# A change to a kernel

A Trainium2 kernel in raw Bass. Each change is traced through the code before it is run; then its result is given, and at the end why.

## The inputs

From the reference program:

~~~python
kernel_name = 'mk_decoder_postln_d1_seqx_r2_e0f250'
~~~

The reference program's inputs, by name, type and shape:

~~~text
x: float32 [8, 512, 512]
ctx_1024: float32 [8, 512, 512]
L0_attn_decay_logit: float32 [512]
L0_attn_W: float32 [512, 512]
L0_attn_b: float32 [512]
L0_attn_conv_w: float32 [512, 1, 5]
L0_attn_conv_b: float32 [512]
L0_xattn_igate_w: float32 [8, 1536]
L0_xattn_igate_b: float32 [8]
L0_xattn_fgate_w: float32 [8, 1536]
L0_xattn_fgate_b: float32 [8]
L0_xattn_ln_scale: float32 [512]
L0_ffn_r1_w: float32 [256, 518]
L0_ffn_r1_b: float32 [256]
L0_ffn_r2_w: float32 [32, 256]
L0_ffn_w_up: float32 [32, 2048, 512]
L0_ffn_w_down: float32 [32, 512, 1024]
L0_ffn_a_up: float32 [16, 256, 512]
L0_ffn_a_down: float32 [16, 512, 128]
~~~

## The kernel

This version passes the check below. Parts that the changes do not touch are left out, as marked.

~~~python
from contextlib import ExitStack
import concourse.bass as bass
# ... lines 3 to 8 stand in the diff
ACT = mybir.ActivationFunctionType
AX = mybir.AxisListType
P = 128
NB, T, D = 8, 512, 512
C = D // P
TB = T // P
NT = NB * TB
TAPS, PAD = 5, 2
NH, DH = 8, 64
NE, NG = 32, 16
# ... lines 19 to 22 left out
CAP = int(1.25 * NB * T / NE)
CAP2 = CAP - P
NTOK = NB * T
NSTAT = 6
GATE = 40
GROW = 72
NP = NH // 2
VW = DH + 1
# ... lines 31 to 37 left out
class Batch:
    def __init__(self, t, off):
        self.t, self.off, self.slot = t, off, off % 2
# ... lines 41 to 47 left out
    def landed(self, dmas=1):
        fixed = 16 * dmas * (self.off // 2 + 1)
        return fixed if isinstance(self.t, int) else self.t * (8 * dmas) + fixed
class Steps:
    def __init__(self, sem, names, lead=0):
        self.sem, self.names, self.lead, self.next = sem, names, lead, 0
        self.index = {n: i for i, n in enumerate(names)}
    def __call__(self, name):
        assert self.names[self.next] == name, (name, self.names[self.next])
        self.next = (self.next + 1) % len(self.names)
        return self.sem
    def at(self, name, b):
        per = len(self.names)
        return self.sem, b.line(per, self.lead * per + self.index[name] + 1)
    def start(self, eng):
        if self.lead:
            eng.sem_inc(self.sem, self.lead * len(self.names))
class Room:
    def __init__(self, arena, size, used=0):
        self.arena, self.size, self.used = arena, size, used
    def take(self, *shape, dt=F32):
# ... lines 69 to 75 stand in the diff
        if dt != F32:
            v = v.bitcast(dt)
        if len(shape) == 2:
            v = v.rearrange("p (a b) -> p a b", a=shape[0])
        if len(shape) == 3:
            v = v.rearrange("p (a b c) -> p a b c", a=shape[0], b=shape[1])
        return v
def run_pipeline(step):
    for n in range(NB + 2):
        step(Batch(0, n), a=n < NB, s=1 <= n <= NB, r=n >= 2, x1=n + 1 < NB, x2=n + 2 < NB)
# ... lines 86 to 94 left out
def decoder_kernel(nc, xT_d, kT_d, v_d, decay_d, WT_d, b_d, cw_d, cb_d, wi_d, wf_d, ib_d, fb_d, ln_d,
                   r1x_d, r1s_d, r1b_d, r2_d, wup_d, wdn_d, aup_d, adn_d, out_d):
    x2_d = nc.dram_tensor("x2_rows", (NTOK + CAP, D), F32, kind="Internal").ap()
    acc_d = nc.dram_tensor("acc_rows", (NTOK + CAP, D), F32, kind="Internal").ap()
    x2_q, acc_q = (t.rearrange("n (g d) -> (n g) d", g=C) for t in (x2_d, acc_d))
    ctx = ExitStack()
    with ctx:
        def sem(name):
            return ctx.enter_context(nc.semaphore(name))
        every = {e: [] for e in ("tensor", "vector", "scalar", "pool")}
        def steps(name, names, lead=3):
            p = Steps(sem(name), names, lead)
            every[name.split("_")[-1]].append(p)
            return p
# ... lines 109 to 114 left out
        ROOM = 51520
        arena = ctx.enter_context(nc.sbuf_tensor("arena", [P, ROOM], F32))
# ... lines 117 to 121 left out
        ident = keep.take(P)
# ... lines 123 to 126 left out
        w_all = keep.take(NT, 2)
        e_all = keep.take(NT, 2)
        tid_l = keep.take(2 * NE)
        w_l = keep.take(2 * NE)
        quarter = keep.take(1)
        idx_l = keep.take(2 * NE, dt=I32)
        iota_e = keep.take(NE)
        idx_g = [keep.take(2, dt=I32) for _ in range(2)]
        idx_s = [keep.take(2, dt=I32) for _ in range(2)]
        room = Room(arena, ROOM)
# ... lines 137 to 157 left out
        xT = room.take(C, T + 2 * PAD)
        ST = room.take(C, T)
        cv = room.take(C, T)
        x1 = [room.take(TB, D) for _ in range(2)]
        qT = [room.take(C, T) for _ in range(2)]
        kT = [room.take(C, T) for _ in range(2)]
        qs = [room.take(INT) for _ in range(2)]
        va = [room.take(TB, NH * VW + PVN - VW) for _ in range(2)]
        Dm = [room.take(2 * T) for _ in range(2)]
        vw = room.take(TB - 1, NH, VW)
        St = room.take(TB - 1, NP, VW)
        x2 = [room.take(TB, D) for _ in range(2)]
        x2T = room.take(C, T)
        raw = x2T.rearrange("p c t -> p (c t)").rearrange("p (a d) -> p a d", a=TB)
        hg = room.take(RM, T)
        wgv = hg[:, 0, 0:C * 32].rearrange("p (c g) -> p c g", c=C)
# ... lines 174 to 179 stand in the diff
        Fr = [room.take(INT, dt=BF16) for _ in range(2)]
        Ff = g_rel.rearrange("p a t -> p (a t)")
        Fm = room.take(INT, dt=BF16)
        gm = room.take(T)
        bfs = [room.take(T, dt=BF16) for _ in range(2)]
        gcol = [room.take(TB, NH) for _ in range(2)]
        en = [room.take(TB, NH) for _ in range(2)]
# ... lines 187 to 209 left out
        pr = room.take(TB, NE)
# ... lines 211 to 213 left out
        oh0 = room.take(TB, NE)
        oh1 = room.take(TB, NE)
        wsum = room.take(TB)
        Wb = bank[0:2]
        Tb = bank[2]
        Bb = bank[3]
# ... lines 220 to 225 left out
        st_x2 = [sem(f"st_x2_{i}") for i in range(2)]
        st_acc = [sem(f"st_acc{i}") for i in range(2)]
# ... lines 228 to 243 left out
        ga_a = steps("gate_scalar", ["parts", "ig", "abs", "relu", "exp", "log", "hi", "m0", "mid", "F", "Fhi", "gcol", "en", "w", "Fm", "Fmid"])
        ga_v = steps("gate_vector", ["cum", "g", "max", "neg", "r1", "lo", "Fr", "Flo"])
# ... lines 246 to 262 left out
        ro_v = steps("router_vector", ["above", "cnt", "extr0", "extr1", "msq", "var", "stats",
                                       "lmax", "lsub"])
        so_v = steps("softmax_vector", ["lsum", "lrec", "prob", "top", "at",
                                       "sum2", "rec2", "oh", "ohs", "save"])
        ro_p = steps("router_pool", ["clamp", "std", "l2"])
        b0 = Batch(0, 0)
        bl = Batch(0, NB - 1)
        xc = xT[:, :, PAD:PAD + T]
        room2 = Room(arena, ROOM)
        wu = [room2.take(C, 2 * INTER) for _ in range(2)]
        wd = [room2.take(J, D) for _ in range(2)]
        au = [room2.take(C, 2 * AINT) for _ in range(2)]
        ad = [room2.take(D) for _ in range(2)]
        late = room2.used
        scT = room2.take(NT // 4, P)
        cmpb = room2.take(NT // 4, P)
        scH = room2.take(NT // 4 * P, dt=BF16)
# ... lines 280 to 307 stand in the diff
        sg = [room3.take(CAP) for _ in range(2)]
        hact = room3.take(J + 1, CAP)
        yy = [room3.take(D + P) for _ in range(2)]
        room4 = Room(arena, ROOM)
        fin = [room4.take(TB, D) for _ in range(NB)]
        ln_st = [room4.take(TB, 6) for _ in range(2)]
        ln_mv = [room4.take(TB, 2) for _ in range(2)]
        ln_rs = [room4.take(TB) for _ in range(2)]
# ... lines 316 to 321 left out
        ld_ad = [sem(f"ld_adown{i}") for i in range(2)]
        ld_g = [sem(f"gathered{i}") for i in range(2)]
        st_y = sem("scattered")
        NSEL = MAXBIT + 1
# ... lines 326 to 340 stand in the diff
        up_v = steps("up_vector", [f"mul{j}" for j in range(J + 1)], 2)
        xr_t = steps("rowsin_tensor", ["x0", "x1"], 2)
        xr_a = steps("rowsin_scalar", ["x0", "x1"], 2)
        yr_t = steps("rowsout_tensor", ["y0", "y1"], 2)
# ... lines 345 to 347 left out
        ld_f = [sem(f"ld_fin{i}") for i in range(NB)]
# ... lines 349 to 355 left out
        def _(sp):
            for done in st_x2 + st_acc:
                sp.sem_inc(done, 16)
            def load_x(b):
                sp.wait_ge(*re_v.at(f"tap{TAPS - 2}_{C - 1}", b - 1))
# ... lines 361 to 367 left out
            def store_x2(b):
                sp.wait_ge(*n3_a.at(f"out{TB - 1}", b))
                for rows, done in ((x2_d, st_x2), (acc_d, st_acc)):
                    dst = rows[0:NTOK].rearrange("(n a p) d -> n p a d", a=TB, p=P)[b.line(1)]
                    sp.dma_start(dst, x2[b.slot]).then_inc(done[b.slot], 16)
# ... lines 373 to 379 left out
            for dst, src in ((a_dec, decay_d), (cw, cw_d), (cb, cb_d), (rb, b_d)):
                sp.dma_start(dst, src).then_inc(ld_first, 16)
# ... lines 382 to 384 left out
            for dst, src in ((wgq[:, :, 0:NH], wi_d[:, 0:C]), (wgk[:, :, 0:NH], wi_d[:, C:2 * C]),
# ... lines 386 to 389 left out
                sp.dma_start(dst, src).then_inc(ld_c, 16)
            for rows in (x2_d, acc_d):
                sp.dma_start(rows[NTOK:NTOK + P], zeros).then_inc(st_dum, 16)
                sp.dma_start(rows[NTOK + P:], zeros[0:CAP2]).then_inc(st_dum, 16)
# ... lines 394 to 396 left out
            sp.wait_ge(*so_v.at("save", bl))
            sp.wait_ge(*ro_t.at("lg", bl))
            for done in st_x2 + st_acc:
                sp.wait_ge(done, 16 * NB // 2 + 16)
# ... lines 401 to 416 left out
            for b in range(NB):
                src = acc_d[0:NTOK].rearrange("(n a p) d -> n p a d", a=TB, p=P)[b]
                sp.dma_start(fin[b], src).then_inc(ld_f[b], 16)
# ... lines 420 to 422 left out
            sp.wait_ge(st_f, 16 * NB)
        @block.tensor
        def _(pe):
            start(pe, "tensor")
            pe.wait_ge(ld_c, 16 * NCONST)
            pe.wait_ge(*cs_p.at("iota", b0))
            pe.wait_ge(*cs_v.at("gkv", b0))
            def broadcast_max(b, h):
                if h == 0:
                    pe.wait_ge(*ga_v.at("lo", b))
                    pe.wait_ge(*ga_a.at("mid", b))
# ... lines 434 to 439 left out
                pe.matmul(Bb[:, :], sel[:, h, :], bfs[b.slot], start=False, stop=True).then_inc(bc_t(f"bc{h}"), 1)
            def broadcast_decay(b, j):
# ... lines 442 to 445 left out
                pe.wait_ge(*ga_v.at("Flo", b))
                pe.wait_ge(*ga_a.at("Fmid", b))
                pe.matmul(Bb[:, 0:INT], selF[0:GROW, j, :], Fr[b.slot][0:GROW, :], start=True, stop=True)\
                    .then_inc(fb_t(f"f{j}"), 1)
            def retention(b, tb):
                pe.wait_ge(*re_v.at(f"tap{TAPS - 2}_{C - 1}", b))
# ... lines 452 to 458 left out
                rows = slice(tb * P, (tb + 1) * P)
# ... lines 460 to 487 left out
            def gates_sum(b):
                pe.wait_ge(*ga_a.at("parts", b))
                pe.matmul(Tb[0:GATE, :], gsum, gpart, start=True, stop=True).then_inc(ga_t("gates"), 1)
            def gate_columns(b):
                pe.wait_ge(*ga_v.at("neg", b))
# ... lines 493 to 497 left out
                m.then_inc(ga_t("cols"), 1)
            def state(b):
                pe.wait_ge(*ga_a.at("w", b))
                pe.wait_ge(*ga_v.at("Flo", b))
                pe.wait_ge(*ga_a.at("Fmid", b))
# ... lines 503 to 507 left out
                for q in range(TB - 1):
# ... lines 509 to 511 left out
                    for h in range(NH):
                        half = slice(h % 2 * DH, h % 2 * DH + DH)
# ... lines 514 to 516 left out
            def scores(b, j):
# ... lines 518 to 521 left out
                for tb in range(TB):
                    rows = slice(tb * P, (tb + 1) * P)
                    for r in range(2):
                        half = slice(r * DH, (r + 1) * DH)
# ... lines 526 to 528 left out
            def values(b, j):
# ... lines 530 to 546 left out
                for q in range(TB - 1):
                    for r in range(2):
                        half = slice(r * DH, (r + 1) * DH)
# ... lines 550 to 553 left out
            def router_in(b, before, tiles):
                for tb in tiles:
# ... lines 556 to 561 left out
                    else:
                        pe.wait_ge(*ro_a.at("lg", b - 1))
                        pe.wait_ge(*st_a.at("S0", bl))
                        pe.wait_ge(*st_v.at("S1", bl))
# ... lines 566 to 568 left out
            def router_stats(b, before):
                pe.wait_ge(*ro_v.at("stats", b))
                pe.wait_ge(*ro_p.at("l2", b))
                if before:
                    pe.wait_ge(*ga_a.at("relu", b + 2))
                else:
                    pe.wait_ge(*st_v.at("S2", bl))
# ... lines 576 to 661 left out
            pe.wait_ge(*so_v.at("save", bl))
            for half in range(2):
                for k in range(4):
                    m = pe.transpose(Wb[half][:, k * P:(k + 1) * P], sc_all[:, half * 4 + k, :], ident)
                m.then_inc(se_t(f"scT{half}"), 1)
# ... lines 667 to 675 stand in the diff
            pe.wait_ge(*se_v.at("masked", b0))
            for half in range(2):
                for k in range(4):
# ... lines 679 to 696 stand in the diff
                    pe.wait_ge(*xr_a.at(f"x{k}", e - 1))
                    for c in range(C * k, C + k):
                        at = c % C * P
                        m = pe.transpose(Xb[k][:, at:at + P], xg[e.slot][:, c * P:(c + 1) * P], ident)
                    m.then_inc(xr_t(f"x{k}"), 1)
            def up(e, j):
# ... lines 703 to 712 left out
                for g in range(2):
                    for c in range(C):
                        w = wu[e.slot][:, c, g * INTER + j * P:g * INTER + (j + 1) * P] if j < J else \
                            au[e.slot][:, c, g * AINT:(g + 1) * AINT]
                        m = pe.matmul(u[:, g * CAP:(g + 1) * CAP], w, xeT[:, c, :], start=(c == 0), stop=(c == C - 1))
# ... lines 718 to 742 left out
        def _(act):
# ... lines 744 to 755 left out
            def raw_rows(b, tb):
# ... lines 757 to 759 left out
                act.activation(raw[:, tb, :], Wb[tb % 2][:, :], ACT.Copy).then_inc(n1_a(f"raw{tb}"), 1)
# ... lines 761 to 787 left out
            def gates_0(b):
                act.wait_ge(*ga_t.at("parts", b))
                act.activation(gpart, Tb[:, :], ACT.Copy).then_inc(ga_a("parts"), 1)
            def gates_1(b):
                act.wait_ge(*ga_v.at("lo", b - 1))
                act.wait_ge(*ga_t.at("gates", b))
                act.activation(g_ig[0:NH], Tb[0:NH, :], ACT.Identity, bias=gbias[0:NH]).then_inc(ga_a("ig"), 1)
                act.activation(g_ab[0:NH], Tb[32:GATE, :], ACT.Abs, bias=gbias[32:GATE]).then_inc(ga_a("abs"), 1)
                act.activation(g_rl[0:NH], Tb[32:GATE, :], ACT.Relu, scale=-1.0, bias=nbias[32:GATE])\
                    .then_inc(ga_a("relu"), 1)
                act.wait_ge(*ga_a.at("abs", b))
                act.activation(g_ab[0:NH], g_ab[0:NH], ACT.Exp, scale=-1.0).then_inc(ga_a("exp"), 1)
                act.wait_ge(*ga_a.at("exp", b))
                act.activation(g_ab[0:NH], g_ab[0:NH], ACT.Ln, bias=1.0).then_inc(ga_a("log"), 1)
            def gates_3(b):
                act.wait_ge(*ga_v.at("max", b))
                act.wait_ge(*ga_v.at("Flo", b - 1))
                act.wait_ge(*bc_t.at(f"bc{NH - 1}", b - 2))
                act.activation(bfs[b.slot][0:NH], g_m[0:NH], ACT.Copy, scale=-1.0).then_inc(ga_a("hi"), 1)
            def gates_4(b):
                act.wait_ge(*ga_v.at("r1", b))
                act.activation(g_m0[0:NH], g_r[0:NH], ACT.Copy).then_inc(ga_a("m0"), 1)
                act.activation(bfs[b.slot][32:GATE], g_r[0:NH], ACT.Copy).then_inc(ga_a("mid"), 1)
            def gates_f(b):
                act.wait_ge(*ga_p.at("fromend", b))
                act.wait_ge(*fb_t.at(f"f{NP - 1}", b - 2))
                act.activation(Ff[0:NH], Ff[0:NH], ACT.Exp, scale=-1.0).then_inc(ga_a("F"), 1)
                act.wait_ge(*ga_a.at("F", b))
                act.activation(Fr[b.slot][0:NH], Ff[0:NH], ACT.Copy).then_inc(ga_a("Fhi"), 1)
            def gates_g(b):
                act.wait_ge(*ga_v.at("Fr", b))
                act.activation(Fm[0:NH], g_r[0:NH, 0:INT], ACT.Copy).then_inc(ga_a("Fm"), 1)
                act.activation(Fr[b.slot][32:GATE], g_r[0:NH, 0:INT], ACT.Copy).then_inc(ga_a("Fmid"), 1)
            def gates_5(b):
                act.wait_ge(*ga_t.at("cols", b))
# ... lines 823 to 825 left out
                cols = Tb[:, 0:TB * GROW].rearrange("p (a g) -> p a g", a=TB)
                act.activation(gcol[b.slot], cols[:, :, 0:NH], ACT.Copy).then_inc(ga_a("gcol"), 1)
                act.activation(en[b.slot], cols[:, :, 32:32 + NH], ACT.Exp).then_inc(ga_a("en"), 1)
                act.activation(wcol, cols[:, :, 64:64 + NH], ACT.Exp).then_inc(ga_a("w"), 1)
            def decays(b, h):
# ... lines 831 to 835 left out
                if h == 0:
                    act.wait_ge(*ga_a.at("gcol", b))
# ... lines 838 to 842 left out
            def first_state(b):
                act.wait_ge(*st_t.at("p0", b))
                act.activation(St[:, 0].rearrange("p j w -> p (j w)"), Wb[0][:, 0:SW], ACT.Copy).then_inc(st_a("S0"), 1)
# ... lines 846 to 854 left out
            def router_stats(b):
                act.wait_ge(*ro_t.at("st", b))
                act.activation(stT[0:NSTAT], Tb[0:NSTAT, :], ACT.Copy).then_inc(ro_a("st"), 1)
            def router_2(b, k):
                act.wait_ge(*ro_t.at("lg", b - 1))
                act.wait_ge(*ro_t.at(f"h{k}", b))
                act.activation(hg[:, k, :], Wb[k][:, :], ACT.Gelu, bias=r1b[:, k:k + 1]).then_inc(ro_a(f"h{k}"), 1)
# ... lines 862 to 866 left out
            def router_4(b):
                act.wait_ge(*ro_v.at("lsub", b))
                act.activation(pr, pr, ACT.Exp).then_inc(ro_a("exp"), 1)
# ... lines 870 to 943 left out
            def expert(e, first, last):
                for j in range(J + 1):
# ... lines 946 to 951 left out
                    act.activation(sg[k], Ub[k][:, 0:CAP], ACT.Silu).then_inc(up_a(f"silu{j}"), 1)
# ... lines 953 to 957 left out
        def _(dve):
# ... lines 959 to 977 left out
            def retained(b, c):
# ... lines 979 to 982 left out
                for i, k in enumerate(k for k in range(TAPS) if k != PAD):
                    if i:
                        dve.wait_ge(*re_v.at(f"tap{i - 1}_{c}", b))
                    dve.scalar_tensor_tensor(cv[:, c, :], xT[:, c, k:k + T], cw[:, c, k:k + 1], cv[:, c, :],
                                             ALU.mult, ALU.add).then_inc(re_v(f"tap{i}_{c}"), 1)
# ... lines 988 to 1003 left out
            def scale_queries(b, j):
# ... lines 1005 to 1009 left out
                dve.tensor_tensor(qs[j % 2], qT[b.slot][:, j, P:T], Bb[:, 0:INT], ALU.mult).then_inc(qs_v(f"qs{j}"), 1)
            def weigh_values(b):
                dve.wait_ge(*ga_a.at("w", b))
                dve.wait_ge(*st_t.at(f"p{TB - 2}", b - 1))
                dve.wait_ge(ld_v[b.slot], b.landed(TB))
                src = va[b.slot][:, 0:TB - 1, 0:NH * VW].rearrange("p a (h w) -> p a h w", h=NH)
                dve.tensor_tensor(vw, src, wcol[:, 0:TB - 1].unsqueeze(3).to_broadcast([P, TB - 1, NH, VW]), ALU.mult)\
                    .then_inc(st_v("vw"), 1)
            def later_states(b):
                for q in (1, 2):
# ... lines 1020 to 1029 left out
                    dve.tensor_tensor(St[:, q], St[:, q], new, ALU.add).then_inc(st_v(f"S{q}"), 1)
            def head_out(b, j):
                pv = Pp[:, :].rearrange("p (r t) -> p r t", r=2)[:, :, 0:TB * PVN].rearrange("p r (a w) -> p r a w", a=TB)
                dve.wait_ge(*pv_t.at(f"pv{j}", b))
                if j == 0:
                    dve.wait_ge(*ga_a.at("en", b))
# ... lines 1036 to 1038 left out
                    dve.wait_ge(st_x2[b.slot], b.landed())
                    dve.wait_ge(st_acc[b.slot], b.landed())
# ... lines 1041 to 1049 left out
                dve.tensor_scalar(den, den, CELL_EPS, None, ALU.add).then_inc(ev_v(f"eps{j}"), 1)
# ... lines 1051 to 1087 left out
            def gates_2(b):
                dve.wait_ge(*ga_a.at("log", b))
                dve.wait_ge(*ga_a.at("relu", b))
                dve.wait_ge(*ga_p.at("fromend", b - 1))
                dve.tensor_tensor_scan(g_cs[0:NH], g_rl[0:NH], g_ab[0:NH], 0.0, ALU.add, ALU.add).then_inc(ga_v("cum"), 1)
                dve.wait_ge(*ga_v.at("cum", b))
                dve.wait_ge(*ga_t.at("cols", b - 1))
                dve.tensor_tensor(gm[0:NH], g_ig[0:NH], g_cs[0:NH], ALU.add).then_inc(ga_v("g"), 1)
                dve.wait_ge(*ga_v.at("g", b))
                dve.tensor_tensor_scan(g_m[0:NH], gm[0:NH], gm[0:NH], -3.0e38, ALU.max, ALU.max).then_inc(ga_v("max"), 1)
                dve.wait_ge(*ga_v.at("max", b))
                dve.tensor_tensor(gm[32:GATE], g_cs[0:NH], g_m[0:NH], ALU.subtract).then_inc(ga_v("neg"), 1)
            def gates_3(b):
                dve.wait_ge(*ga_a.at("hi", b))
                dve.scalar_tensor_tensor(g_r[0:NH], g_m[0:NH], -1.0, bfs[b.slot][0:NH], ALU.mult, ALU.subtract)\
                    .then_inc(ga_v("r1"), 1)
            def gates_4(b):
                dve.wait_ge(*ga_a.at("m0", b))
                dve.tensor_tensor(bfs[b.slot][64:64 + NH], g_r[0:NH], g_m0[0:NH], ALU.subtract).then_inc(ga_v("lo"), 1)
            def gates_f(b):
                dve.wait_ge(*ga_a.at("Fhi", b))
                dve.wait_ge(*ga_a.at("mid", b))
                dve.wait_ge(*ga_v.at("lo", b))
                dve.tensor_tensor(g_r[0:NH, 0:INT], Ff[0:NH], Fr[b.slot][0:NH], ALU.subtract).then_inc(ga_v("Fr"), 1)
            def gates_g(b):
                dve.wait_ge(*ga_a.at("Fm", b))
                dve.tensor_tensor(Fr[b.slot][64:64 + NH], g_r[0:NH, 0:INT], Fm[0:NH], ALU.subtract).then_inc(ga_v("Flo"), 1)
            def router_sparse(b, part):
# ... lines 1116 to 1127 left out
                m.then_inc(ro_v("cnt"), 1)
            def router_extreme(b, k):
# ... lines 1130 to 1132 left out
                dve.tensor_reduce(st6[:, :, 2 + k], x2[b.slot], AX.X, (ALU.min, ALU.max)[k]).then_inc(ro_v(f"extr{k}"), 1)
            def router_stats(b):
# ... lines 1135 to 1139 left out
                dve.scalar_tensor_tensor(rvar, rsq, 1.0 / (D - 1.0), rt, ALU.mult, ALU.subtract).then_inc(ro_v("var"), 1)
                dve.tensor_scalar(st6[:, :, 0], rsum, 1.0 / D, None, ALU.mult)
                dve.wait_ge(*ro_v.at("cnt", b))
                dve.tensor_scalar(st6[:, :, 5], nz, 1.0 / D, None, ALU.mult).then_inc(ro_v("stats"), 1)
            def softmax_1(b):
                dve.wait_ge(*ro_a.at("lg", b))
                dve.wait_ge(*so_v.at("save", b - 1))
                dve.tensor_reduce(nmx, lg, AX.X, ALU.max).then_inc(ro_v("lmax"), 1)
# ... lines 1148 to 1150 left out
            def softmax_2(b):
                dve.wait_ge(*ro_a.at("exp", b))
                dve.tensor_reduce(wsum, pr, AX.X, ALU.add).then_inc(so_v("lsum"), 1)
# ... lines 1154 to 1159 left out
            def top_two(b):
# ... lines 1161 to 1167 left out
                dve.tensor_tensor(wsum, top8[:, :, 0], top8[:, :, 1], ALU.add).then_inc(so_v("sum2"), 1)
# ... lines 1169 to 1172 left out
                io = iota_e.unsqueeze(1).to_broadcast([P, TB, NE])
# ... lines 1174 to 1176 left out
                dve.tensor_tensor(tiles_of(w_all, b), top8[:, :, 0:2], wsum.unsqueeze(2).to_broadcast([P, TB, 2]),
                                  ALU.mult).then_inc(so_v("oh"), 1)
                dve.wait_ge(*so_v.at("oh", b))
                dve.tensor_tensor(oh0, oh0, oh1, ALU.add).then_inc(so_v("ohs"), 1)
# ... lines 1181 to 1186 left out
            def step(n, a, s, r, x1, x2):
# ... lines 1188 to 1249 left out
                if n.off == NB + 1:
                    softmax_2(n - 2)
                    top_two(n - 2)
            for c in range(C):
                retained(b0, c)
                if c == 0:
                    dve.wait_ge(ld_c, 16 * NCONST)
                    dve.tensor_scalar(nbias[32:GATE], gbias[32:GATE], -1.0, None, ALU.mult)
                    dve.tensor_tensor(wgk, wgk, wgv, ALU.add).then_inc(cs_v("gkv"), 1)
# ... lines 1259 to 1264 stand in the diff
                    .then_inc(se_v(f"scT{half}"), 1)
            for c in range(C):
                dve.memset(quarter[CAP2 * c:CAP2 * (c + 1)], float(c))
            dve.memset(thr, 1 << MAXBIT).then_inc(se_v("thr"), 1)
            dve.wait_ge(*se_v.at("scT1", b0))
            upper = scT.rearrange("p a b -> p (a b)").bitcast(BF16).rearrange("p (n k) -> p n k", k=2)[:, :, 1]
# ... lines 1271 to 1279 stand in the diff
                dve.wait_ge(*se_v.at(f"bit{i}", b0))
                below = 1 << (MAXBIT - i - 1) if i < NSEL - 1 else 0
                dve.scalar_tensor_tensor(thr, bit, below, thr, ALU.bitwise_xor, ALU.bitwise_xor)\
                    .then_inc(se_v(f"thr{i}"), 1)
                dve.wait_ge(*se_v.at(f"thr{i}", b0))
            dve.tensor_scalar(gt, scT, thf, None, ALU.is_gt, ALU.add, accum_out=cnt).then_inc(se_v("gt"), 1)
            dve.wait_ge(*se_t.at("gtc", b0))
            dve.tensor_scalar(need, Tb[:, 0:1], -1.0, float(CAP), ALU.mult, ALU.add).then_inc(se_v("need"), 1)
            dve.tensor_scalar(off, thf, 0.0, 2.0, ALU.is_equal, ALU.mult).then_inc(se_v("off"), 1)
            dve.wait_ge(*se_v.at("off", b0))
            dve.tensor_tensor(off, off, thf, ALU.add).then_inc(se_v("eqthr"), 1)
            dve.wait_ge(*se_v.at("eqthr", b0))
            dve.tensor_scalar(eq, scT, off, None, ALU.is_equal).then_inc(se_v("eq"), 1)
            dve.wait_ge(*se_v.at("eq", b0))
            def flat(ap):
                return ap.rearrange("p a b -> p (a b)")
            one_row = ones.to_broadcast([P, NT // 4 * P])
            dve.tensor_tensor_scan(flat(cmpb), one_row, flat(eq), 0.0, ALU.mult, ALU.add).then_inc(se_v("eqscan"), 1)
            dve.wait_ge(*se_t.at("eqo", b0))
            dve.tensor_copy(base, Tb[:, 0:1]).then_inc(se_v("eqoff"), 1)
            dve.wait_ge(*se_v.at("eqoff", b0))
            dve.tensor_scalar(cmpb, cmpb, base, need, ALU.add, ALU.is_le).then_inc(se_v("eqok"), 1)
            dve.wait_ge(*se_v.at("eqok", b0))
            dve.tensor_tensor(cmpb, cmpb, eq, ALU.mult).then_inc(se_v("eqsel"), 1)
            dve.wait_ge(*se_v.at("eqsel", b0))
            dve.tensor_tensor(gt, gt, cmpb, ALU.add).then_inc(se_v("sel"), 1)
            dve.wait_ge(*se_v.at("sel", b0))
            dve.tensor_tensor_scan(flat(pos), one_row, flat(gt), 0.0, ALU.mult, ALU.add).then_inc(se_v("scan"), 1)
            dve.wait_ge(*se_t.at("selo", b0))
            dve.tensor_copy(base, Tb[:, 0:1]).then_inc(se_v("selbase"), 1)
            dve.wait_ge(*se_v.at("selbase", b0))
            dve.scalar_tensor_tensor(pos, pos, base, gt, ALU.add, ALU.mult).then_inc(se_v("masked"), 1)
            for half in range(2):
                dve.wait_ge(*se_t.at(f"posT{half}", b0))
# ... lines 1314 to 1369 stand in the diff
                dve.wait_ge(*yr_t.at("y0", e))
                dve.tensor_scalar(yy[e.slot][:, 0:D], Yb[0][:, :], w[:, 0:1], None, ALU.mult).then_inc(yr_v("y0"), 1)
                dve.wait_ge(*yr_t.at("y1", e))
                dve.tensor_scalar(yy[e.slot][:, D:], Yb[1][:, 0:P], w[:, 1:2], None, ALU.mult).then_inc(yr_v("y1"), 1)
            def expert(e, first, last):
                for j in range(J + 1):
# ... lines 1376 to 1379 left out
                    u = Ub[k][:, CAP:2 * CAP]
# ... lines 1381 to 1389 left out
            for i in range(NB + 1):
                if i < NB:
# ... lines 1392 to 1409 left out
        def _(pool):
            start(pool, "pool")
            def select(ap, pattern, base_, mult, op, fill, done):
                pool.affine_select(out=ap, in_=ap, pattern=pattern, compare_op=op, fill=fill, base=base_,
                                   channel_multiplier=mult).then_inc(done, 1)
            pool.memset(ident, 0.0).then_inc(cs_p("ident0"), 1)
# ... lines 1416 to 1431 left out
            pool.tensor_copy(identh, ident).then_inc(cs_p("identh"), 1)
            pool.memset(gsum, 0.0).then_inc(cs_p("gsum0"), 1)
            last = "gsum0"
            for c in range(C):
                for k in range(2):
                    pool.wait_ge(*cs_p.at(last, b0))
                    last = f"gs{c}{k}"
                    select(gsum[:, 32 * k:32 * k + NH], [[-1, NH]], -32 * c - NH * k, 1, ALU.not_equal, 1.0, cs_p(last))
            pool.iota(iota_e, pattern=[[1, NE]], base=0, channel_multiplier=0,
                      allow_small_or_imprecise_dtypes=True).then_inc(cs_p("iota"), 1)
            pool.wait_ge(*cs_v.at("misc", b0))
            def power(var, rs, eps, done_eps, wait_eps, done):
                pool.tensor_scalar(rs, var, eps, None, ALU.add).then_inc(done_eps, 1)
                pool.wait_ge(*wait_eps)
                pool.tensor_tensor(rs, rs, negh, ALU.pow).then_inc(done, 1)
            def affine(mv, rs, nb, done, b, tail):
                pool.tensor_scalar(rs, mv[:, :, 1], LN_EPS, None, ALU.add).then_inc(done("eps" + tail), 1)
                pool.tensor_scalar(nb, mv[:, :, 0], -1.0, None, ALU.mult).then_inc(done("minus" + tail), 1)
                pool.wait_ge(*done.at("eps" + tail, b))
                pool.tensor_tensor(rs, rs, negh, ALU.pow).then_inc(done("rstd" + tail), 1)
                pool.wait_ge(*done.at("rstd" + tail, b))
                pool.wait_ge(*done.at("minus" + tail, b))
                pool.tensor_tensor(nb, nb, rs, ALU.mult).then_inc(done("shift" + tail), 1)
# ... lines 1455 to 1460 left out
            def gate_chunks(b):
                pool.wait_ge(*ga_v.at("max", b))
                pool.wait_ge(*ga_t.at("cols", b - 1))
                pool.wait_ge(*ga_v.at("Fr", b - 1))
                pool.wait_ge(*ro_p.at("l2", b - 2))
                pool.wait_ge(*n1_p.at("shift", b))
                m3 = g_m[0:NH].rearrange("p (a t) -> p a t", a=TB)
                gm3 = gm.rearrange("p (a t) -> p a t", a=TB)
                ends = m3[:, 0:TB - 1, P - 1:P].to_broadcast([NH, TB - 1, P])
                pool.tensor_tensor(gm3[64:64 + NH, 0:TB - 1], gm3[0:NH, 0:TB - 1], ends, ALU.subtract)\
# ... lines 1471 to 1476 stand in the diff
                    power(mv2[:, :, 1], rs2, LN_EPS, l2_p("eps2"), l2_p.at("eps2", n - 2), l2_p("rstd2"))
                if r:
                    pool.wait_ge(*l2_v.at("aggr3", n - 2))
                    affine(mv3, rs3, nb3, l2_p, n - 2, "3")
                if a:
                    pool.wait_ge(*n1_v.at("aggr", n))
                    pool.wait_ge(*n1_a.at(f"out{TB - 1}", n - 1))
                    affine(mv1, rs1, nb1, n1_p, n, "")
                if r:
# ... lines 1486 to 1508 stand in the diff
                pool.wait_ge(*xr_t.at("x1", e - 2))
                columns(e, idx_g, ig_p("copy"))
                pool.wait_ge(*ig_p.at("copy", e))
                hold(pool)
                for k, (cols, rows) in enumerate(((slice(0, D), x2_d), (slice(D, D + P), x2_q))):
                    pool.indirect_dma_start(out=xg[e.slot][:, cols], out_offset=None, in_=rows,
                                            in_offset=bass.IndirectOffsetOnAxis(ap=idx_g[e.slot][:, k:k + 1], axis=0))\
                        .then_inc(ld_g[e.slot], 16)
            def scatter(e):
                if e.off:
# ... lines 1519 to 1523 left out
                for k, (cols, rows) in enumerate(((slice(0, D), acc_d), (slice(D, D + P), acc_q))):
                    pool.indirect_dma_start(out=rows,
                                            out_offset=bass.IndirectOffsetOnAxis(ap=idx_s[e.slot][:, k:k + 1], axis=0),
                                            in_=yy[e.slot][:, cols], in_offset=None, compute_op=ALU.add)\
                        .then_inc(st_y, 16)
            pool.wait_ge(*lf_v.at("idx", b0))
# ... lines 1530 to 1590 left out
~~~

## The check

Each version is built for the chip and then run in the instruction-level simulator with its race detector on. The run must end, and the outputs must be finite and agree with the reference within bounds. A version can fail by a data race, a semaphore race, a deadlock, NaN or inf, wrong values, a read of memory that it has not written, or a refusal by the build. The simulator fills memory that was never written with NaN and refuses most reads of bytes that still belong to an earlier tile.

## Change 1, to the kernel above

~~~diff
--- before.py
+++ after.py
@@ -3,6 +3,7 @@
 from concourse import mybir
 F32 = mybir.dt.float32
 BF16 = mybir.dt.bfloat16
+F16 = mybir.dt.float16
 I32 = mybir.dt.int32
 U32 = mybir.dt.uint32
 ALU = mybir.AluOpType
@@ -69,7 +70,7 @@
         n = 1
         for s in shape:
             n *= s
-        words = n if dt != BF16 else (n + 1) // 2
+        words = n if dt not in (BF16, F16) else (n + 1) // 2
         at, self.used = self.used, self.used + words + words % 2
         assert self.used <= self.size, (self.used, self.size)
         v = self.arena[:, at:at + words]
@@ -174,6 +175,7 @@
         junk2 = hg.rearrange("p k t -> p (k t)").bitcast(BF16).rearrange("p (a d) -> p a d", a=TB)
         stT = room.take(T)
         zeros = room.take(2 * D)
+        g_at = room.used
         g_ab, g_rl, g_ig, g_cs, g_m, g_r = (room.take(T) for _ in range(6))
         g_m0 = room.take(T, dt=BF16)
         g_rel = room.take(TB - 1, P)
@@ -280,28 +282,37 @@
         cmpH = room2.take(NT // 4 * P, dt=BF16)
         thr = room2.take(1, dt=I32)
         bit = room2.take(1, dt=I32)
-        cnt = room2.take(1)
+        cnt = room2.take(2, dt=F16)[:, 0:1]
         need = room2.take(1)
         gt = room2.take(NT // 4, P)
         eq = room2.take(NT // 4, P)
         pos = room2.take(NT // 4, P)
         base = room2.take(1)
-        blk = room2.take(P)
-        low = room2.take(P)
-        posT = room2.take(NT, NE)
-        ohk = room2.take(NT, NE)
+        prod = eq.rearrange("p a t -> p (a t)").rearrange("p (t e) -> p t e", t=NT)
+        posT = gt.rearrange("p a t -> p (a t)").rearrange("p (t e) -> p t e", t=NT)
         emp = room2.take(2 * NE)
         off = room2.take(1)
         slot = room2.take(2, NT)
-        shi = room2.take(2, NT)
-        slo = room2.take(2, NT)
-        tid = room2.take(NT)
-        iota_h = room2.take(2 * NE)
-        iota_l = room2.take(P)
-        iota_s = room2.take(2 * NE)
         LG = 8
-        Lh = [room2.take(LG, P) for _ in range(2)]
-        Hh = [room2.take(LG, 2, 2 * NE) for _ in range(2)]
+        TERMS = 5
+        oh = room2.take(2, NT, NE, dt=BF16)
+        hh = room2.take(2 * NT * TERMS * NE, dt=BF16).rearrange("p (k t x e) -> p k t x e", k=2, t=NT, x=TERMS)
+        wh = room2.take(NT, 2, dt=BF16)
+        wm = room2.take(NT, 2, dt=BF16)
+        wl = room2.take(NT, 2, dt=BF16)
+        wr = room2.take(NT, 2)
+        Lh = [room2.take(LG, CAP, dt=BF16) for _ in range(3)]
+        rest = room2.take(TERMS * NE, dt=BF16)
+        assert room2.used <= g_at
+        early = Room(arena, g_at + 4 * T, g_at)
+        blk = early.take(P)
+        low = early.take(P)
+        blk_f = early.take(P, dt=F16)
+        blk_h = early.take(P, dt=BF16)
+        iota_l = early.take(CAP, dt=BF16)
+        iota_s = early.take(2 * NE)
+        row_in = early.take(1)
+        row_at = early.take(NT)
         room3 = Room(arena, ROOM, late)
         xg = [room3.take(D + P) for _ in range(2)]
         xeT = room3.take(C, CAP)
@@ -326,15 +337,16 @@
         se_v = steps("sel_vector", ["scT0", "scT1", "thr", "upper"] +
                      [x for i in range(NSEL) for x in (f"cmp{i}", f"bit{i}", f"thr{i}")] +
                      ["gt", "need", "off", "eqthr", "eq", "eqscan", "eqoff", "eqok", "eqsel", "sel", "scan",
-                      "selbase", "masked", "posT0", "posT1", "oh0", "pr0", "s0", "oh1", "pr1", "s1",
-                      "hi", "lo_", "hi2"], 0)
+                      "selbase", "masked", "posT0", "posT1", "pr0", "s0", "pr1", "s1"], 0)
         se_p = steps("sel_pool", ["blk0", "blk1", "low1", "blk2", "blk3", "low2", "blk4", "blk5", "low3", "blk6",
                                   "blk7", "iotas"], 0)
+        hh_v = steps("choice_vector", [f"r{i}" for i in range(29)], 0)
         se_t = steps("sel_tensor", ["scT0", "scT1"] + [f"cnt{i}" for i in range(NSEL)] +
                      ["gtc", "eqo", "selo", "posT0", "posT1"], 0)
-        li_v = steps("list_vector", [f"{x}{i}" for i in range(2 * NT // LG) for x in ("oh", "w", "t")], 0)
+        li_v = steps("list_vector", [f"oh{i}" for i in range(2 * NT // LG)], 0)
         li_t = steps("list_tensor", [f"m{i}" for i in range(2 * NT // LG)], 0)
-        lf_v = steps("listfin_vector", ["tid", "w", "empty", "fill", "rows", "spread_w", "idx"], 0)
+        lf_v = steps("listfin_vector", ["rest", "copied0", "mid0", "w0", "copied1", "mid1", "w1", "empty", "fill",
+                                        "rows", "idx"], 0)
         lf_t = steps("listfin_tensor", ["spread"], 0)
         up_t = steps("up_tensor", [f"up{j}" for j in range(J + 1)], 2)
         up_a = steps("up_scalar", [f"silu{j}" for j in range(J + 1)], 2)
@@ -667,9 +679,9 @@
             pe.wait_ge(*se_p.at("iotas", b0))
             for i in range(NSEL):
                 pe.wait_ge(*se_v.at(f"cmp{i}", b0))
-                pe.matmul(Tb[:, 0:1], blk, cnt, start=True, stop=True).then_inc(se_t(f"cnt{i}"), 1)
+                pe.matmul(Tb[:, 0:1], blk_f, cnt, start=True, stop=True).then_inc(se_t(f"cnt{i}"), 1)
             last = slice(P - 1, P)
-            for name, w, after, col in (("gtc", blk, "gt", cnt), ("eqo", low, "eqscan", cmpb[:, NT // 4 - 1, last]),
+            for name, w, after, col in (("gtc", blk_f, "gt", cnt), ("eqo", low, "eqscan", cmpb[:, NT // 4 - 1, last]),
                                         ("selo", low, "scan", pos[:, NT // 4 - 1, last])):
                 pe.wait_ge(*se_v.at(after, b0))
                 pe.matmul(Tb[:, 0:1], w, col, start=True, stop=True).then_inc(se_t(name), 1)
@@ -679,18 +691,19 @@
                     m = pe.transpose(Wb[half][:, k * P:(k + 1) * P], pos[:, half * 4 + k, :], ident)
                 m.then_inc(se_t(f"posT{half}"), 1)
             for i in range(2 * NT // LG):
-                pe.wait_ge(*li_v.at(f"t{i}", b0))
+                pe.wait_ge(*li_v.at(f"oh{i}", b0))
+                k, lh = i * LG // NT, Lh[i % 3]
                 for j in range(LG):
-                    m = pe.matmul(Tb[:, 0:4 * NE], Lh[i % 2][:, j], Hh[i % 2][:, j].rearrange("p a b -> p (a b)"),
-                                  start=(i + j == 0), stop=(i * LG + j == 2 * NT - 1))
+                    cols = hh[:, k, i * LG % NT + j].rearrange("p x e -> p (x e)")
+                    pe.matmul(Tb[:, 0:TERMS * NE], lh[:, j, 0:P], cols, start=(i + j == 0), stop=(i * LG + j == 2 * NT - 1))
+                for j in range(LG):
+                    cols = hh[:, k, i * LG % NT + j].rearrange("p x e -> p (x e)")
+                    c = slice(CAP2 * (j % C), CAP2 * (j % C + 1))
+                    m = pe.matmul(Bb[c, 0:TERMS * NE], lh[:, j, P:CAP], cols, start=(i * LG + j < C),
+                                  stop=(i * LG + j >= 2 * NT - C))
                 m.then_inc(li_t(f"m{i}"), 1)
-            pe.wait_ge(*lf_v.at("rows", b0))
-            for k, src in enumerate((tid_l, w_l)):
-                rest = src.rearrange("p (e k) -> p e k", k=2)[0:CAP2, :, 1]
-                for c in range(C):
-                    m = pe.matmul(Bb[CAP2 * c:CAP2 * (c + 1), k * NE:(k + 1) * NE], ident[0:CAP2, 0:CAP2], rest,
-                                  start=True, stop=True)
-            m.then_inc(lf_t("spread"), 1)
+            pe.wait_ge(*lf_v.at("rest", b0))
+            pe.matmul(Wb[0][:, 0:TERMS * NE], blk_h, rest, start=True, stop=True).then_inc(lf_t("spread"), 1)
             def rows_in(e):
                 pe.wait_ge(ld_g[e.slot], e.landed(2))
                 for k in range(2):
@@ -1259,6 +1272,8 @@
             run_pipeline(step)
             dve.wait_ge(*so_v.at("save", bl))
             dve.wait_ge(*se_p.at("iotas", b0))
+            for done in st_x2 + st_acc:
+                dve.wait_ge(done, 16 * NB // 2 + 16)
             for half in range(2):
                 dve.wait_ge(*se_t.at(f"scT{half}", b0))
                 dve.tensor_copy(scT[:, half * 4:half * 4 + 4, :], Wb[half][:, :].rearrange("p (k t) -> p k t", k=4))\
@@ -1271,9 +1286,43 @@
             dve.tensor_copy(scH, upper).then_inc(se_v("upper"), 1)
             dve.wait_ge(*se_v.at("upper", b0))
             thf = thr.bitcast(F32)
+            def choices(i):
+                half = NT // 2
+                if i < 4:
+                    k, tiles = i // 2, slice(i % 2 * half, i % 2 * half + half)
+                    dve.tensor_tensor(oh[:, k, tiles], iota_e.unsqueeze(1).to_broadcast([P, half, NE]),
+                                      e_all[:, tiles, k:k + 1].to_broadcast([P, half, NE]), ALU.is_equal)\
+                        .then_inc(hh_v(f"r{i}"), 1)
+                elif i == 4:
+                    dve.tensor_copy(wh, w_all).then_inc(hh_v("r4"), 1)
+                elif i == 5:
+                    dve.wait_ge(*hh_v.at("r4", b0))
+                    dve.tensor_tensor(wr, w_all, wh, ALU.subtract).then_inc(hh_v("r5"), 1)
+                elif i == 6:
+                    dve.wait_ge(*hh_v.at("r5", b0))
+                    dve.tensor_copy(wm, wr).then_inc(hh_v("r6"), 1)
+                elif i == 7:
+                    dve.wait_ge(*hh_v.at("r6", b0))
+                    dve.tensor_tensor(wl, wr, wm, ALU.subtract).then_inc(hh_v("r7"), 1)
+                elif i < 28:
+                    x, k, tiles = (i - 8) % TERMS, (i - 8) // TERMS // 2, (i - 8) // TERMS % 2
+                    tiles = slice(tiles * half, tiles * half + half)
+                    dve.wait_ge(*hh_v.at("r7", b0))
+                    if x == 0:
+                        op = dve.tensor_scalar(hh[:, k, tiles, 0], oh[:, k, tiles], row_in, None, ALU.mult)
+                    else:
+                        by = row_at[:, tiles].unsqueeze(2) if x == 1 else (wh, wm, wl)[x - 2][:, tiles, k:k + 1]
+                        op = dve.tensor_tensor(hh[:, k, tiles, x], oh[:, k, tiles], by.to_broadcast([P, half, NE]), ALU.mult)
+                    op.then_inc(hh_v(f"r{i}"), 1)
+                elif i == 28:
+                    last_rows = iota_s.rearrange("p (e k) -> p e k", k=2)[:, :, 1]
+                    dve.scalar_tensor_tensor(last_rows, quarter.to_broadcast([P, NE]), -float(CAP2), last_rows,
+                                             ALU.mult, ALU.add).then_inc(hh_v("r28"), 1)
+                    dve.memset(slot, 0.0)
             for i in range(NSEL):
                 src, out = (scH, cmpH) if MAXBIT - i >= 16 else (scT, cmpb)
                 dve.tensor_scalar(out, src, thf, None, ALU.is_ge, ALU.add, accum_out=cnt).then_inc(se_v(f"cmp{i}"), 1)
+                choices(i)
                 dve.wait_ge(*se_t.at(f"cnt{i}", b0))
                 dve.tensor_scalar(bit, Tb[:, 0:1], float(CAP), float(1 << (MAXBIT - i)), ALU.is_lt, ALU.mult)\
                     .then_inc(se_v(f"bit{i}"), 1)
@@ -1314,56 +1363,50 @@
                 dst = posT.rearrange("p (g k) e -> p k g e", g=4)[:, half * 4:half * 4 + 4]
                 dve.tensor_copy(dst, Wb[half][:, :].rearrange("p (k g e) -> p k g e", k=4, g=4))\
                     .then_inc(se_v(f"posT{half}"), 1)
-            io = iota_e.unsqueeze(1).to_broadcast([P, NT, NE])
+            def list_rows(i):
+                k = i * LG // NT
+                if i >= 3:
+                    dve.wait_ge(*li_t.at(f"m{i - 3}", b0))
+                dve.wait_ge(*se_v.at(f"s{k}", b0))
+                for j in range(LG):
+                    t = i * LG % NT + j
+                    m = dve.tensor_scalar(Lh[i % 3][:, j], iota_l, slot[:, k, t:t + 1], None, ALU.is_equal)
+                m.then_inc(li_v(f"oh{i}"), 1)
             for k in range(2):
                 if k:
                     dve.wait_ge(*se_v.at("s0", b0))
-                dve.tensor_tensor(ohk, io, e_all[:, :, k:k + 1].to_broadcast([P, NT, NE]), ALU.is_equal)\
-                    .then_inc(se_v(f"oh{k}"), 1)
-                dve.wait_ge(*se_v.at(f"oh{k}", b0))
-                dve.tensor_tensor(ohk, ohk, posT, ALU.mult).then_inc(se_v(f"pr{k}"), 1)
+                dve.tensor_tensor(prod, oh[:, k], posT, ALU.mult).then_inc(se_v(f"pr{k}"), 1)
                 dve.wait_ge(*se_v.at(f"pr{k}", b0))
-                dve.tensor_reduce(slot[:, k, :], ohk, AX.X, ALU.add).then_inc(se_v(f"s{k}"), 1)
-            dve.wait_ge(*se_v.at("s1", b0))
-            dve.tensor_scalar(shi, slot, float(P), None, ALU.is_gt).then_inc(se_v("hi"), 1)
-            dve.wait_ge(*se_v.at("hi", b0))
-            dve.scalar_tensor_tensor(slo, shi, -float(P), slot, ALU.mult, ALU.add).then_inc(se_v("lo_"), 1)
-            dve.scalar_tensor_tensor(shi, e_all.rearrange("p t k -> p k t"), 2.0, shi, ALU.mult, ALU.add)\
-                .then_inc(se_v("hi2"), 1)
-            dve.wait_ge(*se_v.at("hi2", b0))
-            for i in range(2 * NT // LG):
-                k, tiles = i * LG // NT, slice(i * LG % NT, i * LG % NT + LG)
-                if i >= 2:
-                    dve.wait_ge(*li_t.at(f"m{i - 2}", b0))
-                lh, hh = Lh[i % 2], Hh[i % 2]
-                dve.tensor_tensor(lh, iota_l.unsqueeze(1).to_broadcast([P, LG, P]),
-                                  slo[:, k, tiles].unsqueeze(2).to_broadcast([P, LG, P]), ALU.is_equal)
-                dve.tensor_tensor(hh[:, :, 0, :], iota_h.unsqueeze(1).to_broadcast([P, LG, 2 * NE]),
-                                  shi[:, k, tiles].unsqueeze(2).to_broadcast([P, LG, 2 * NE]), ALU.is_equal)\
-                    .then_inc(li_v(f"oh{i}"), 1)
-                dve.wait_ge(*li_v.at(f"oh{i}", b0))
-                dve.tensor_tensor(hh[:, :, 1, :], hh[:, :, 0, :],
-                                  w_all[:, tiles, k:k + 1].to_broadcast([P, LG, 2 * NE]), ALU.mult).then_inc(li_v(f"w{i}"), 1)
-                dve.wait_ge(*li_v.at(f"w{i}", b0))
-                dve.tensor_tensor(hh[:, :, 0, :], hh[:, :, 0, :],
-                                  tid[:, tiles].unsqueeze(2).to_broadcast([P, LG, 2 * NE]), ALU.mult)\
-                    .then_inc(li_v(f"t{i}"), 1)
+                dve.tensor_reduce(slot[:, k, :], prod, AX.X, ALU.add).then_inc(se_v(f"s{k}"), 1)
+                if k == 0:
+                    list_rows(0)
+                    list_rows(1)
+            for i in range(2, 2 * NT // LG):
+                list_rows(i)
+            pairs = [t.rearrange("p (e k) -> p e k", k=2) for t in (tid_l, w_l, idx_l)]
             dve.wait_ge(*li_t.at(f"m{2 * NT // LG - 1}", b0))
-            dve.tensor_copy(tid_l, Tb[:, 0:2 * NE]).then_inc(lf_v("tid"), 1)
-            dve.tensor_copy(w_l, Tb[:, 2 * NE:4 * NE]).then_inc(lf_v("w"), 1)
-            dve.wait_ge(*lf_v.at("tid", b0))
+            dve.tensor_copy(rest, Bb[:, 0:TERMS * NE]).then_inc(lf_v("rest"), 1)
+            for k, found in enumerate((Tb, Wb[0])):
+                if k:
+                    dve.wait_ge(*lf_t.at("spread", b0))
+                terms = [found[:, x * NE:(x + 1) * NE] for x in range(TERMS)]
+                dve.tensor_copy(pairs[0][:, :, k], terms[0])
+                dve.tensor_copy(pairs[1][:, :, k], terms[2]).then_inc(lf_v(f"copied{k}"), 1)
+                dve.wait_ge(*lf_v.at(f"copied{k}", b0))
+                dve.tensor_tensor(pairs[0][:, :, k], pairs[0][:, :, k], terms[1], ALU.add)
+                dve.tensor_tensor(pairs[1][:, :, k], pairs[1][:, :, k], terms[3], ALU.add).then_inc(lf_v(f"mid{k}"), 1)
+                dve.wait_ge(*lf_v.at(f"mid{k}", b0))
+                dve.tensor_tensor(pairs[1][:, :, k], pairs[1][:, :, k], terms[4], ALU.add).then_inc(lf_v(f"w{k}"), 1)
+            dve.wait_ge(*lf_v.at("mid1", b0))
             dve.tensor_scalar(emp, tid_l, 0.0, None, ALU.is_equal).then_inc(lf_v("empty"), 1)
             dve.wait_ge(*lf_v.at("empty", b0))
             dve.tensor_tensor(emp, emp, iota_s, ALU.mult).then_inc(lf_v("fill"), 1)
             dve.wait_ge(*lf_v.at("fill", b0))
             dve.scalar_tensor_tensor(tid_l, tid_l, -1.0, emp, ALU.add, ALU.add).then_inc(lf_v("rows"), 1)
             dve.wait_ge(*lf_v.at("rows", b0))
-            dve.tensor_copy(idx_l, tid_l)
-            dve.wait_ge(*lf_t.at("spread", b0))
-            dve.tensor_copy(w_l.rearrange("p (e k) -> p e k", k=2)[:, :, 1], Bb[:, NE:2 * NE]).then_inc(lf_v("spread_w"), 1)
-            dve.wait_ge(*lf_v.at("spread_w", b0))
-            dve.tensor_scalar(idx_l.rearrange("p (e k) -> p e k", k=2)[:, :, 1], Bb[:, 0:NE], float(C), quarter,
-                              ALU.mult, ALU.add).then_inc(lf_v("idx"), 1)
+            dve.tensor_copy(pairs[2][:, :, 0], pairs[0][:, :, 0])
+            dve.tensor_scalar(pairs[2][:, :, 1], pairs[0][:, :, 1], float(C), quarter, ALU.mult, ALU.add)\
+                .then_inc(lf_v("idx"), 1)
             def rows_out(e):
                 dve.wait_ge(*is_p.at("copy", e - 1))
                 w = w_l.rearrange("p (e k) -> p e k", k=2)[:, e.line(1)]
@@ -1471,6 +1514,24 @@
                     .then_inc(ga_p("toend"), 1)
                 pool.wait_ge(*ga_p.at("toend", b))
                 pool.tensor_tensor(g_rel[0:NH], m3[:, 1:], ends, ALU.subtract).then_inc(ga_p("fromend"), 1)
+            def selection_tables():
+                pool.wait_ge(*ga_a.at("Fmid", bl))
+                pool.wait_ge(*ga_v.at("Flo", bl))
+                pool.memset(blk, 0.0)
+                pool.memset(low, 0.0).then_inc(se_p("blk0"), 1)
+                for i, d in enumerate((0, -1, 1, -2, 2, -3, 3)):
+                    pool.wait_ge(*se_p.at(f"blk{i}", b0))
+                    if d < 0:
+                        select(low, [[-1, P]], -32 * d, 1, ALU.not_equal, 1.0, se_p(f"low{-d}"))
+                    select(blk, [[-1, P]], -32 * d, 1, ALU.not_equal, 1.0, se_p(f"blk{i + 1}"))
+                pool.wait_ge(*se_p.at("blk7", b0))
+                pool.tensor_copy(blk_f, blk)
+                pool.tensor_copy(blk_h, blk)
+                pool.iota(iota_l, pattern=[[1, CAP]], base=1, channel_multiplier=0, allow_small_or_imprecise_dtypes=True)
+                pool.iota(row_in, pattern=[[0, 1]], base=1, channel_multiplier=1, allow_small_or_imprecise_dtypes=True)
+                pool.iota(row_at, pattern=[[P, NT]], base=0, channel_multiplier=0, allow_small_or_imprecise_dtypes=True)
+                pool.iota(iota_s.rearrange("p (e k) -> p e k", k=2), pattern=[[0, NE], [P, 2]], base=NTOK + 1,
+                          channel_multiplier=1, allow_small_or_imprecise_dtypes=True).then_inc(se_p("iotas"), 1)
             def step(n, a, s, r, x1, x2):
                 if r:
                     pool.wait_ge(*l2_v.at("aggr2", n - 2))
@@ -1486,23 +1547,13 @@
                     roots(n - 2)
                 if a:
                     gate_chunks(n)
+                if n.off == NB:
+                    selection_tables()
             run_pipeline(step)
             pool.wait_ge(*so_v.at("save", bl))
             pool.wait_ge(*ro_t.at("lg", bl))
             for done in st_x2 + st_acc:
                 pool.wait_ge(done, 16 * NB // 2 + 16)
-            pool.memset(blk, 0.0)
-            pool.memset(low, 0.0).then_inc(se_p("blk0"), 1)
-            for i, d in enumerate((0, -1, 1, -2, 2, -3, 3)):
-                pool.wait_ge(*se_p.at(f"blk{i}", b0))
-                if d < 0:
-                    select(low, [[-1, P]], -32 * d, 1, ALU.not_equal, 1.0, se_p(f"low{-d}"))
-                select(blk, [[-1, P]], -32 * d, 1, ALU.not_equal, 1.0, se_p(f"blk{i + 1}"))
-            pool.iota(iota_l, pattern=[[1, P]], base=1, channel_multiplier=0, allow_small_or_imprecise_dtypes=True)
-            pool.iota(iota_h, pattern=[[1, 2 * NE]], base=0, channel_multiplier=0, allow_small_or_imprecise_dtypes=True)
-            pool.iota(tid, pattern=[[P, NT]], base=1, channel_multiplier=1, allow_small_or_imprecise_dtypes=True)
-            pool.iota(iota_s.rearrange("p (e k) -> p e k", k=2), pattern=[[0, NE], [P, 2]], base=NTOK + 1,
-                      channel_multiplier=1, allow_small_or_imprecise_dtypes=True).then_inc(se_p("iotas"), 1)
             def columns(e, ix, done):
                 pool.tensor_copy(ix[e.slot], idx_l.rearrange("p (e k) -> p e k", k=2)[:, e.line(1)]).then_inc(done, 1)
             def gather(e):
~~~

### Trace

1. Hunks in order.
 - F16 is added, and `take` packs it at two per word.
 - `g_at` marks the arena word where `g_ab` begins.
 - room2: `cnt` becomes fp16. `prod` aliases `eq` and `posT` aliases `gt`. `oh`, `hh`, `wh/wm/wl/wr`, three `Lh` buffers and `rest` are new.
 - `early` lays `blk`, `low`, `blk_f`, `blk_h`, `iota_l`, `iota_s`, `row_in` and `row_at` over `g_ab`.
 - Names change in se_v, li_v and lf_v, and `hh_v` has 29 names.
 - PE: fp16 counts; list matmuls into Tb and four quadrants of Bb; `spread` into Wb[0].
 - DVE: waits on the x2/acc stores, `choices`, `list_rows` and a new list tail.
 - Pool: tables move to the end of step NB.

2. Space. early takes 128+128+64+64+80+64+2+32 = 562 words against 2048, so it covers `g_ab` and 50 words of `g_rl`. The selection part of room2 sums to 3072+8+3072+132+1024+5120+96+64+1920+80 = 14588 words. The old one was about 13100. The printed takes before `g_at` reach at least 36468 words. INTER and AINT are left out, so `late` cannot be formed. With INTER 512 and AINT 128, `late` would be 15360 and room2 would end near 29948. `assert room2.used <= g_at` is therefore not contradicted.

3. Can the early tables hit live gate data? Pool waits for `ga_a.at("Fmid", bl)` and `ga_v.at("Flo", bl)`. Readers and writers of `g_ab` and `g_rl` are abs, relu, exp, log (ACT) and cum (DVE), all earlier in those step lists. Batch bl is the last gate batch. `g_rel`, `g_r` and `g_m` lie beyond the 562 words. The two waits close this for the printed users; aliases in the left-out lines cannot be checked.

4. Can that placement deadlock? Fmid for bl needs Pool's `fromend` for bl, issued by `gate_chunks` at step NB-1. The tables come last in step NB, after that step's Pool work. No printed line makes gates of bl depend on Pool's step NB+1. There is no cycle in the printed code.

5. Removed cover. DVE's old `iotas` wait implied `save`, `lg` and all x2/acc stores. Now DVE waits `save` of bl itself, and `save` follows `lg` through softmax. The new loop waits each store semaphore for 16*8//2+16 = 80. The increments are 16 from `sp.sem_inc` plus 4*16 from the slot's batches, so 80 is the full total. Pool's step NB+1 norm and `l2` work feeds `router_stats`, then `lg`, then `save`. Its results are consumed before DVE touches room2. The `zeros` DMAs' wait is in left-out lines, but those DMAs are issued in the prologue.

6. Pool tables. `blk0` is incremented by `low`'s memset; i=0 gives blk1; i=1 gives low1, blk2; i=2 blk3; i=3 low2, blk4; the last gives blk7. That matches se_p. The copies follow the `blk7` wait. The last iota alone increments, as the replaced block did. Does the page warning on Pool cores matter? A copy reads the same partitions that its own core wrote, and it also has a wait. `iota_l` to 160 is exact in bf16; `row_in` and `row_at` are fp32.

7. fp16 count. Each partition of `scT` holds 1024 values, so `cnt` is at most 1024, exact in fp16. `blk_f` is 0/1 and both matmul operands are fp16; PSUM sums in fp32. The next cmp overwrites `cnt` only after the `cnt{i}` wait. Whether the builder objects to an fp16 `accum_out` is not something the Trainium skill says. The value needs no more precision.

8. `choices`. It must reach i=28, so NSEL ≥ 29. MAXBIT is left out. For probabilities up to 1.0 (0x3F800000) the top bit is 29, giving 30 trips. i=0: k=0, tiles 0..15; i=3: k=1, tiles 16..31. i=4..7 split w into three bf16 terms, each waiting on the previous. i=8: x=0, k=0, first half; i=17: x=4, k=0, second half; i=27: x=4, k=1, second half. All 20 pieces are written once. `row_at` is at most 3968 = 31*128, exact in bf16. The `r7` wait also covers `oh` from r0..r3.

9. i=28: `last_rows` becomes NTOK+129+p-32*(p//32) = NTOK+129+p%32. After the -1 it is NTOK+128..NTOK+159, inside NTOK+CAP. `quarter` was set by memsets before `thr`, and the `upper` wait covers them. Pool's write of `iota_s` precedes through `iotas`.

10. Aliases. `posT` overwrites `gt` after DVE waits for `se_t posT{half}`, which follows `masked`, the last read of `gt`. `prod` overwrites `eq`, last read at `eqsel`. PE reads neither. For k=1 the `s0` wait protects `prod`. `slot`'s memset at i=28 is followed by later DVE waits before `s0` writes it.

11. `list_rows`. i=0,1 come after s0; i=2 uses Lh[2]; i=3 waits m0 and reuses Lh[0]; i=7 waits m4 and reuses Lh[1]. i=4..7 use k=1 and wait s1. PE waits `oh{i}`, issued later on DVE than every `hh` write, and DVE is a strict FIFO. The scalars are fp32 [P,1] slices.

12. PSUM accumulation. Tb starts at i=j=0 and stops at 63. For Bb, j=0..3 at i=0 start quadrants 0..3 and indices 60..63 stop them. Does a start in one quadrant clear another's bits? The Trainium skill's PSUM page makes `first_mm` clear the bank only in the quadrants written. Each group has M=32 at 32c, so the groups are independent. Tb is another bank.

13. Is bf16 `rest` exact? Every (slot, expert) has one token, so each quadrant entry is one bf16 term or 0. `blk_h` (p≡q mod 32) adds the four quadrants and repeats the sum on all of them. Wb[0] was last read at posT0 by DVE, before oh0. DVE reads Bb after m7 and Wb[0] after `spread`; no engine shares a bank then.

14. Tail. The lf_v order is rest, copied0, mid0, w0, copied1, mid1, w1, empty, fill, rows, idx, as listed. Each add takes one PSUM input. Column 1 becomes 4*row + quarter for slot 128+p%32, matching `x2_q`. An empty slot sums to 0 and a real one to at least 1. wh+wm+wl restores w. Pool's gather over room3 waits `idx`, after the last reads of Lh, hh, `rest` and Wb[0].

15. Weighing. No printed line yields a fault. The riskiest new access is Pool's early write over `g_ab`, closed by the Fmid/Flo waits. The residue is hidden sizes, hidden aliases and the fp16 accumulator. The forecast is a pass.

Verdict before the run: it passes the check (chance of passing: 84 in 100).

### Result

The version failed with a data race.

~~~text
RaceCondition: Single-core race (core 0)
READ(arena) without proper synchronization with prior op WRITE(arena) which is DVE instruction #1201, but this READ is only synchronized with DVE instructions through #1200.
Prior Instruction I-7866 : DVE TensorCopy wait:S[sel_tensor]>=36 out=[dt.float32@arena_set+30728:[[51520, 128], [32, 4], [256, 4], [1, 32]]] in=[dt.float32@bank0_set:[[512, 128], [1, 512]]]  update:S[sel_vector]++1
Current Instruction I-7869 : DVE TensorTensor out=[dt.float32@arena_set+31752:[[51520, 128], [1, 1024]]] in=[dt.bfloat16@arena_set+67864:[[103040, 128], [1, 1024]], dt.float32@arena_set+30728:[[51520, 128], [1, 1024]]] op=AluOpType.mult  update:S[sel_vector]++1
~~~

## Trying a fix

The message names DVE's copy I-7866, the write of `posT` for `posT1`, with output at arena word 30728. It is DVE instruction #1201. I-7869 is the first `prod` product, which reads the same word as its fp32 input, while its own synchronisation reaches only #1200. Before the change, `oh0` came between them, and `dve.wait_ge(*se_v.at("oh0", b0))` covered the earlier `posT1` on the same semaphore. The change moved the one-hots into `choices` and removed that wait. `if k:` supplies a wait only for k=1, and the wait for `posT1` of `se_t` covers PE's transposes, not DVE's copy. The repair must wait for DVE's `posT1` before `pr0`; this one count also covers `posT0`. The other printed same-engine reads in the new lists and tail have their waits.

~~~diff
--- before.py
+++ after.py
@@ -1374,6 +1374,5 @@
                 m.then_inc(li_v(f"oh{i}"), 1)
             for k in range(2):
-                if k:
-                    dve.wait_ge(*se_v.at("s0", b0))
+                dve.wait_ge(*se_v.at("s0" if k else "posT1", b0))
                 dve.tensor_tensor(prod, oh[:, k], posT, ALU.mult).then_inc(se_v(f"pr{k}"), 1)
                 dve.wait_ge(*se_v.at(f"pr{k}", b0))
~~~

The first product now waits until both `posT` copies have completed; the second keeps its `s0` wait. Both increments are issued before their waits, so no deadlock or changed step count follows, and no space is added. `oh` is already covered by `r7`. The remaining risk is a fault that the stop at `pr0` hid, in the list matmuls, the `rest` sum or the reuse of the selection room. Their printed waits and arithmetic hold, so a pass is likely. Chance of passing: 88 in 100.

The patched version passed the check.

The pass confirms that the missing wait was the fault and that it hid no second one the check finds; the patched version was not run on a chip. The patch cures it, gives up no overlap beyond the needed order, and keeps the change. "the write of `posT` for `posT1`" is false: word 30728 is where half 0 starts and half 1 starts at 30856, so I-7866 is the `posT0` copy.

## Why change 1 failed

The Trainium skill's VectorE page states the deciding rule: DRAIN does not make a same-engine read-after-write safe.

The page's measurement saw stale tails in the directly following op, and one intervening op removed them. Here the half-1 copy is directly adjacent, but its last columns are read late in the multiply. Whether a chip returns stale words is therefore unclear.

The trace in hindsight. Step 10 went wrong. It checked `posT` over `gt` and `prod` over `eq` only for overwriting too early, and never asked what orders the first `pr0` read after the `posT0` and `posT1` writes. Step 5 listed the cover lost with the Pool block but did not do the same for the removed DVE wait on `oh{k}`. Step 15's "No printed line yields a fault" was therefore false: the printed lines show the unprotected read.

Step 2 used assumed values of INTER and AINT for `late`. Word 30728 for `gt`, less 3072 and 8, gives `late` = 27648, so the new room2 ends at 42236, above the partial 36468 counted for `g_at`. The figure "near 29948" follows from the assumed values and does not describe this kernel. The space check rested on a guess, although the build did accept the layout. The sum of 14588 itself recounts correctly.

Step 8's inference of NSEL 30 agrees with the message: the wait of 36 on `sel_tensor` is the count for `posT0` when NSEL is 30.

To carry over. When a change hoists a VectorE producer and drops the wait on it, check which earlier writes that same cumulative wait also covered. The next VectorE read of those bytes still needs a semaphore wait that covers those writes, either its own or one passed earlier on VectorE, or an explicit drain; queue order does not replace it.
